# A change to a kernel

A Trainium2 kernel in raw Bass. Each change is traced through the code before it is run; then its result is given, and at the end why.

## The inputs

From the reference program:

~~~python
kernel_name = 'mk_decoder_postln_d4_seqx_r4_2b7e84'
~~~

The reference program's inputs, by name, type and shape:

~~~text
x: float32 [4, 512, 512]
ctx_512: float32 [4, 512, 128]
L0_attn_slope_rate: float32 [16, 1, 1]
L0_attn_W_qkvu: float32 [2048, 512]
L0_attn_W_out: float32 [512, 512]
L0_ffn_gate_w: float32 [512, 8]
L0_ffn_up_w: float32 [512, 2048]
L0_ffn_down_w: float32 [2048, 512]
L0_ffn_expert_weight: float32 [512, 512]
L0_ffn_ln_gamma: float32 [512]
L0_ffn_ln_beta: float32 [512]
L1_attn_qkv_w: float32 [16, 48]
L1_attn_conv_w0: float32 [8, 1, 3, 3]
L1_attn_conv_b0: float32 [8]
L1_attn_conv_w1: float32 [8, 1, 3, 3]
L1_attn_conv_b1: float32 [8]
L1_attn_proj_w: float32 [16, 16]
L1_attn_proj_b: float32 [16]
L1_attn_ln_w: float32 [16]
L1_attn_ln_b: float32 [16]
L1_xattn_Wq: float32 [128, 128]
L1_xattn_Wk: float32 [128, 128]
L1_xattn_gamma_raw: float32 []
L1_ffn_w_gate: float32 [2048, 512]
L1_ffn_w_up: float32 [2048, 512]
L1_ffn_w_down: float32 [512, 2048]
L2_attn_WQ_w: float32 [512, 512]
L2_attn_WQ_b: float32 [512]
L2_attn_WK_w: float32 [512, 512]
L2_attn_WK_b: float32 [512]
L2_attn_WV_w: float32 [512, 512]
L2_attn_WV_b: float32 [512]
L2_attn_WO_w: float32 [512, 512]
L2_attn_WO_b: float32 [512]
L2_xattn_Wq: float32 [512, 512]
L2_xattn_Wkv_expand: float32 [1024, 128]
L2_xattn_Wout: float32 [512, 512]
L2_ffn_gate_weight: float32 [64, 512]
L2_ffn_w_gate: float32 [64, 512, 192]
L2_ffn_w_up: float32 [64, 512, 192]
L2_ffn_w_down: float32 [64, 192, 512]
L3_attn_Wq: float32 [512, 512]
L3_attn_bq: float32 [512]
L3_attn_Wk: float32 [512, 512]
L3_attn_bk: float32 [512]
L3_attn_Wv: float32 [512, 512]
L3_attn_bv: float32 [512]
L3_attn_Wc: float32 [512, 512]
L3_attn_bc: float32 [512]
L3_xattn_W_k: float32 [128, 128]
L3_xattn_b_k: float32 [128]
L3_xattn_ln_gamma: float32 [512]
L3_xattn_ln_beta: float32 [512]
L3_ffn_w1: float32 [2048, 512]
L3_ffn_b1: float32 [2048]
L3_ffn_w2: float32 [512, 2048]
L3_ffn_b2: float32 [512]
~~~

## The kernel

This version passes the check below. Parts that the changes do not touch are left out, as marked.

~~~python
import numpy as np
import concourse.bass as bass
from concourse import mybir
F32 = mybir.dt.float32
BF16 = mybir.dt.bfloat16
F32R = mybir.dt.float32r
U32 = mybir.dt.uint32
I32 = mybir.dt.int32
ALU = mybir.AluOpType
ACT = mybir.ActivationFunctionType
AX = mybir.AxisListType
P = 128
# ... lines 13 to 62 left out
    def start(self, by, out, in_, *key, **kw):
        i, turn = self.n % len(self.sems), self.n // len(self.sems)
        self.n += 1
        if turn:
            if by.met.get(self.sems[i].name, 0) < 16 * turn:
                by.met[self.sems[i].name] = 16 * turn
                by.queue.wait_ge(self.sems[i], 16 * turn)
        by.queue.dma_start(out, in_, **kw).then_inc(self.sems[i], 16)
        self.counted["dma", self.stage, key] = i, 16 * turn + 16
# ... lines 72 to 93 left out
class K:
    def __init__(self, nc, ins, out, counted):
        self.nc, self.ins, self.out = nc, ins, out
# ... lines 97 to 100 left out
        self.sp = Engine(nc, "sp", nc.sync, counted)
        self.dma = Transfers(nc, 24, counted)
# ... lines 103 to 153 left out
        self.dma.stage = label
# ... lines 155 to 161 left out
    def start(self):
        nc, dma, sp, dve, pool = self.nc, self.dma, self.sp, self.dve, self.pool
        self.X = self.alloc([NT, D])
        self.idf = self.alloc([P])
        self.idb = self.alloc([P], BF16)
        self.mq = self.alloc([P], BF16)
        self.mk = self.alloc([P], BF16)
        self.nhalf = self.alloc([32])
        self.st = self.alloc([4, 8])
        self.mv = self.alloc([4, 4])
        self.zb = [self.alloc([D]) for _ in range(4)]
        self.thr = self.alloc([NT])
        self.bsc = self.alloc([8])
        self.mex, self.mrow = self.alloc([2, 3]), self.alloc([2])
        self.base = self.off
        for e in (self.pe, self.act, dve, pool):
            e.begin("start")
        dma.stage = "start"
        self.stages.append("start")
        tmp = self.view(self.base, [3, P])
        dma.start(sp, self.idf, self.ins["c_ident"], "ident")
        dma.start(sp, tmp, self.ins["c_masks"], "masks")
        self.load_x(0)
        dve.wait_ge(dma, "masks")
        nc.vector.tensor_copy(self.idb, tmp[:, 0, :]).then_inc(*dve.done("idb"))
        nc.vector.tensor_copy(self.mq, tmp[:, 1, :]).then_inc(*dve.done("mq"))
        nc.vector.tensor_copy(self.mk, tmp[:, 2, :]).then_inc(*dve.done("mk"))
        nc.gpsimd.memset(self.nhalf, -0.5).then_inc(*pool.done("nhalf"))
    def load_x(self, b):
        self.dma.start(self.sp, self.X[:, 4 * b:4 * b + 4, :], self.ins["x"][b].rearrange("(t p) d -> p t d", p=P), "x", b)
# ... lines 192 to 219 left out
            t = self.tr(b[:, kk, :], self.X[:, i, kk * P:(kk + 1) * P])
        t.then_inc(*self.pe.done("xt", i))
def similarity_parts(k):
    o = k.W - 5000
    k.tCT, k.tW = k.view(o, [4, 512]), k.view(o + 2048, [2, P])
    k.tQK = [k.view(o + 2304 + 512 * j, [512]) for j in range(2)]
    k.tSS = [k.view(o + 3328 + 512 * j, [512]) for j in range(2)]
    k.tw = k.view(o + 4352, [512])
    k.tm8 = k.view(o + 4864, [8])
SIM = 1.0 / (float(np.sqrt(np.float32(32))) * 4)
TICKS = 19
def thresholds_pe(k, ring):
    pe, act, dve, dma = k.pe, k.act, k.dve, k.dma
    for n in range(NT + 1):
        if n < NT:
            b = n // 4
            if n % 4 == 0:
                for j in range(2):
                    r = ring().take("tqk", b, j, by=((act, "tqk", b, j),))
                    pe.wait_ge(dma, "t_ctx", stage="l0attn")
                    pe.wait_ge(dma, "t_w", stage="l0attn")
                    k.mm(r, k.tW[:, j, :], k.tCT[:, b, :], True, True).then_inc(*pe.done("tqk", b, j))
            r = ring().take("ts", n, by=((act, "ts", n),))
            pe.wait_ge(act, "tqk", b, 1, stage=k.thr_stage(4 * b))
            k.mm(r, k.tQK[0][:, n % 4 * P:n % 4 * P + P], k.tQK[1], True, True).then_inc(*pe.done("ts", n))
        if n:
            for j in range(TICKS):
                yield
def thresholds_act(k, ring):
    nc, pe, act, dve = k.nc, k.pe, k.act, k.dve
    for n in range(NT + 1):
        if n < NT:
            b = n // 4
            if n % 4 == 0:
                for j in range(2):
                    act.wait_ge(pe, "tqk", b, j)
                    if b:
                        act.wait_ge(pe, "ts", n - 1, stage=k.thr_stage(n - 1))
                    nc.scalar.activation(k.tQK[j], ring().of("tqk", b, j), ACT.Copy, scale=SIM if j == 0 else 1.0).then_inc(
                        *act.done("tqk", b, j))
            act.wait_ge(pe, "ts", n)
            if n >= 2:
                act.wait_ge(dve, "tfree", n - 2, stage=k.thr_stage(n - 1))
            nc.scalar.activation(k.tSS[n % 2], ring().of("ts", n), ACT.Copy).then_inc(*act.done("ts", n))
        if n:
            for j in range(TICKS):
                yield
def thresholds_dve(k, ring):
    nc, act, dve = k.nc, k.act, k.dve
    for n in range(NT):
        s = k.tSS[n % 2]
        dve.wait_ge(act, "ts", n, stage=k.thr_stage(n))
        dve.settle()
        nc.vector.max(k.tm8, s).then_inc(*dve.done())
        for j in range(TICKS):
            dve.settle()
            nc.vector.match_replace(k.tw, k.tm8, k.tw if j else s, -3.0e38).then_inc(*(dve.done() if j else dve.done("tfree", n)))
            dve.settle()
            nc.vector.max(k.tm8, k.tw).then_inc(*dve.done())
            if j == TICKS - 1:
                dve.settle()
                nc.vector.tensor_copy(k.thr[:, n:n + 1], k.tm8[:, 0:1]).then_inc(*dve.done("thr", n))
            yield
def advance(part, steps):
    for _ in range(steps):
        next(part, None)
BIT_WEIGHTS = ("L1_ffn_w_gate", "L1_ffn_w_up", "L1_ffn_w_down")
def bits_place(k):
    k.bR, k.bO = [k.alloc([512]) for _ in range(3)], [k.alloc([512], BF16) for _ in range(2)]
    k.bpart, k.bones = k.alloc([16]), k.alloc([P])
    k.bD = k.nc.dram_tensor("bit_weights", [3, P, 8192], BF16, kind="Internal").ap()
def bits_sp(k):
    sp, dve, dma = k.sp, k.dve, k.dma
    def leave(g):
        n, c = divmod(g, 32)
        if g >= 0 and c >= 16:
            sp.wait_ge(dve, "bits", g)
            dma.start(sp, k.bD[n, :, 512 * (c - 16):512 * (c - 16) + 512], k.bO[g % 2], "bits out", g)
    for g in range(96):
        n, c = divmod(g, 32)
# ... lines 300 to 305 stand in the diff
    leave(95)
def bits_pe(k, ring):
    for n in range(3):
        for j in range(17):
            yield
        b = ring.take("bmean", n, by=((k.dve, "bmean", n),))
        k.pe.wait_ge(k.dve, "bsum", n)
        k.pe.wait_ge(k.pool, "bones")
        k.mm(b[:, 0:1], k.bones, k.bsc[:, n:n + 1], True, True).then_inc(*k.pe.done("bmean", n))
        for j in range(17):
            yield
def bits_dve(k, ring):
    nc, dve, dma = k.nc, k.dve, k.dma
    for n in range(3):
        for c in range(16):
            g = 32 * n + c
            dve.wait_ge(dma, "bits", g)
            nc.vector.tensor_reduce(k.bpart[:, c:c + 1], k.bR[g % 3], AX.X, ALU.add, apply_absolute_value=True).then_inc(
                *dve.done("bits", g))
            yield
        dve.settle()
        nc.vector.tensor_reduce(k.bsc[:, n:n + 1], k.bpart, AX.X, ALU.add).then_inc(*dve.done("bsum", n))
        yield
        dve.wait_ge(k.pe, "bmean", n)
        nc.vector.tensor_scalar(k.bsc[:, n:n + 1], ring.of("bmean", n)[:, 0:1], 1.0 / (2048 * 512), 1e-5, ALU.mult, ALU.max).then_inc(
            *dve.done("bmean", n))
        dve.wait_ge(dve, "bmean", n)
        nc.vector.reciprocal(k.bsc[:, 4 + n:5 + n], k.bsc[:, n:n + 1]).then_inc(*dve.done("brec", n))
        yield
        dve.wait_ge(dve, "brec", n)
        for c in range(16):
            g = 32 * n + 16 + c
            w, o = k.bR[g % 3], k.bO[g % 2]
            dve.wait_ge(dma, "bits", g)
            nc.vector.tensor_scalar(w, w, k.bsc[:, 4 + n:5 + n], 1.0, ALU.mult, ALU.min).then_inc(*dve.done("scaled", g))
            dve.wait_ge(dve, "scaled", g)
            nc.vector.tensor_scalar(w, w, -1.0, MAGIC, ALU.max, ALU.add).then_inc(*dve.done("rounded", g))
            dve.wait_ge(dve, "rounded", g)
            if c >= 2:
                dve.wait_ge(dma, "bits out", g - 2)
            nc.vector.tensor_scalar(o, w, MAGIC, None, ALU.subtract).then_inc(*dve.done("bits", g))
            yield
def l0_attn(k):
    nc, ins, pe, act, dve, pool, sp, dma = k.nc, k.ins, k.pe, k.act, k.dve, k.pool, k.sp, k.dma
    k.stage("l0attn")
    k.off = k.base
    WQ, WO = k.alloc([4, 2048]), k.alloc([4, 512])
    SQ, SK = k.alloc([4]), k.alloc([16])
    IO, DT, QD = k.alloc([3, P]), k.alloc([16, P]), k.alloc([4, P])
    KD, KD16, EB, BM, eb1 = k.alloc([512]), k.alloc([16]), k.alloc([4, P]), k.alloc([P]), k.alloc([4])
    R, S4, OB = k.banks(0, 3), k.banks(3, 4), k.banks(7, 1)
    XT, QT, KT = ([k.alloc([4, P]) for _ in range(2)] for _ in range(3))
    V, UT = ([k.alloc([4, P]) for _ in range(3)] for _ in range(2))
    QS, KS, O2, ON = ([k.alloc([4, P]) for _ in range(2)] for _ in range(4))
    PT = k.alloc([16, P])
    KV, KVt = k.alloc([4, P]), k.alloc([4, P])
    rs = k.alloc([NT, 4])
    bits_place(k)
    similarity_parts(k)
    assert k.off <= k.W - 5000
    k.ring = R
    k.thr_stage = lambda n: "l0attn" if n < 5 else "l0ffn"
    k.thr_parts = [f(k, lambda: k.ring) for f in (thresholds_pe, thresholds_act, thresholds_dve)]
# ... lines 369 to 394 stand in the diff
                    b = R.take(name, i, by=((act, name, i),))
                    pe.wait_ge(dma, "wq", j)
                    if name == "v":
                        for kk in range(4):
                            t = k.mm(b, XT[i % 2][:, kk, :], WQ[:, kk, 1024:1536], kk == 0, kk == 3)
                    else:
                        b = quad(b)
                        for m in range(4):
                            for kk in range(4):
                                t = k.mm(b[:, m, :], WQ[:, kk, 512 * j + P * m:512 * j + P * m + P], XT[i % 2][:, kk, :], kk == 0,
                                         kk == 3)
                    t.then_inc(*pe.done(name, i))
            elif s == 2:
                pe.wait_ge(act, "q", i)
                pe.wait_ge(act, "k", i)
                b = [quad(S4.take("s", i, g, by=((dve, "pt", i, g),))) for g in range(4)]
                for m in range(4):
                    for g in range(4):
                        t = k.mm(b[g][:, m, :], KT[i % 2][four[g], m, :], QT[i % 2][four[g], m, :], True, True)
                        if m == 3:
                            t.then_inc(*pe.done("s", i, g))
                b = quad(R.take("kn", i, by=((act, "kn", i),)))
                for m in range(4):
                    t = k.tr(b[:, m, :], KT[i % 2][:, m, :])
                t.then_inc(*pe.done("kn", i))
            elif s == 3:
                ob = quad(OB.take("o", i, by=((dve, "on", i),)))
                if i % 4:
                    pe.wait_ge(pool, "qs", i)
                    pe.wait_ge(*(pool, "kv", i - 1) if (i - 1) % 4 else (dve, "kvm", i - 1))
                    for m in range(4):
                        t = k.mm(ob[:, m, :], KV[:, m, :], QS[i % 2][:, m, :], m == 0, False)
                    t.then_inc(*pe.done("inter", i))
                if i % 4 != 3:
                    b = quad(R.take("kv", i, by=((dve, "kvm", i),)))
                    pe.wait_ge(pool, "ks", i)
                    pe.wait_ge(act, "v", i)
                    for m in range(4):
                        t = k.mm(b[:, m, :], KS[i % 2][:, m, :], V[i % 3][:, m, :], True, True)
                    t.then_inc(*pe.done("kv", i))
                pe.wait_ge(dve, "pt", i, 3)
                pe.wait_ge(act, "v", i)
                for m in range(4):
                    for g in range(4):
                        t = k.mm(ob[four[g], m, :], V[i % 3][:, m, four[g]], PT[:, 4 * m + g, :], i % 4 == 0 and m == 0, m == 3)
                t.then_inc(*pe.done("o", i))
            else:
                b = R.take("ss", i, by=((dve, "ms", i),))
                pe.wait_ge(pool, "ss", i)
                pe.wait_ge(pool, "bones")
                k.mm(b[:, 0:1], O2[i % 2][:, 0, :], k.bones[:, 0:1], True, True).then_inc(*pe.done("ss", i))
                b = R.take("y", i, by=((dve, "z", i),))
                pe.wait_ge(dve, "on", i)
                pe.wait_ge(dma, "wo")
                for kk in range(4):
                    t = k.mm(b, ON[i % 2][:, kk, :], WO[:, kk, :], kk == 0, kk == 3)
                t.then_inc(*pe.done("y", i))
    def scalar():
        part = k.thr_parts[1]
        act.wait_ge(dve, "decays")
        nc.scalar.activation(DT, DT, ACT.Exp).then_inc(*act.done("DT"))
        nc.scalar.activation(QD, QD, ACT.Exp).then_inc(*act.done("QD"))
        nc.scalar.activation(KD16, KD16, ACT.Exp).then_inc(*act.done("KD16"))
        nc.scalar.activation(eb1, eb1, ACT.Exp).then_inc(*act.done("eb1"))
        for s, i in skew(NT, LAGS):
            if s == 0:
# ... lines 461 to 467 stand in the diff
                act.wait_ge(pe, "q", i)
                nc.scalar.activation(QT[i % 2], quad(R.of("q", i)), ACT.Silu).then_inc(*act.done("q", i))
                act.wait_ge(pe, "k", i)
                nc.scalar.activation(KT[i % 2], quad(R.of("k", i)), ACT.Silu).then_inc(*act.done("k", i))
                act.wait_ge(pe, "v", i)
                act.wait_ge(pe, "o", i - 3)
                nc.scalar.activation(V[i % 3], quad(R.of("v", i)), ACT.Copy).then_inc(*act.done("v", i))
                act.wait_ge(pe, "u", i)
                act.wait_ge(dve, "on", i - 3)
                nc.scalar.activation(UT[i % 3], quad(R.of("u", i)), ACT.Copy).then_inc(*act.done("u", i))
            elif s == 2:
                act.wait_ge(pe, "kn", i)
                act.wait_ge(pe, "o", i - 2)
                nc.scalar.activation(KS[i % 2], quad(R.of("kn", i)), ACT.Copy).then_inc(*act.done("kn", i))
            elif s == 3:
                act.wait_ge(pe, "o", i)
                act.wait_ge(pe, "ss", i - 2)
                nc.scalar.activation(O2[i % 2], quad(OB.of("o", i)), ACT.Square).then_inc(*act.done("sq", i))
    def vector():
        part = k.thr_parts[2]
        bits = bits_dve(k, R)
        for name in ("slope_q", "slope_k", "c_iota", "c_block"):
            dve.wait_ge(dma, name)
        for h in range(16):
            nc.vector.tensor_scalar(DT[:, h, :], IO[:, 1, :], SK[:, h:h + 1], -1.0, ALU.mult, ALU.mult).then_inc(*dve.done())
        for m in range(4):
            nc.vector.tensor_scalar(QD[:, m, :], IO[:, 0, :], SQ[:, m:m + 1], -1.0, ALU.mult, ALU.mult).then_inc(*dve.done())
        nc.vector.tensor_scalar(KD16, SK, IO[:, 2, 0:1], -1.0, ALU.mult, ALU.mult).then_inc(*dve.done())
        nc.vector.tensor_scalar(eb1, SQ, -128.0, None, ALU.mult).then_inc(*dve.done("decays"))
        dve.wait_ge(act, "KD16")
        nc.vector.tensor_copy(KD.rearrange("p (h d) -> p h d", d=32), KD16.unsqueeze(2).to_broadcast([P, 16, 32])).then_inc(
            *dve.done("KD"))
        dve.wait_ge(act, "eb1")
        for m in range(4):
# ... lines 502 to 510 stand in the diff
                dve.wait_ge(act, "DT")
                dve.wait_ge(pe, "o", i - 1)
                for g in range(4):
                    dve.wait_ge(pe, "s", i, g)
                    nc.vector.tensor_tensor(pv[:, g], quad(S4.of("s", i, g)), dv[:, g], ALU.mult).then_inc(*dve.done("pt", i, g))
            elif s == 3:
                if i % 4 != 3:
                    dve.wait_ge(pe, "kv", i)
                    if i % 4 == 0:
                        dve.wait_ge(pe, "inter", i - 1)
                    elif i % 4 == 2:
                        dve.wait_ge(pool, "kv", i - 1)
                    nc.vector.tensor_tensor(KVt if i % 4 else KV, quad(R.of("kv", i)), mask, ALU.mult).then_inc(*dve.done("kvm", i))
                dve.wait_ge(act, "sq", i)
                dve.wait_ge(act, "u", i)
                dve.wait_ge(pe, "y", i - 2)
                nc.vector.tensor_tensor(ON[i % 2], quad(OB.of("o", i)), UT[i % 3], ALU.mult).then_inc(*dve.done("on", i))
            elif s == 4:
                dve.wait_ge(pe, "ss", i)
                nc.vector.tensor_scalar(rs[:, i, 1:2], R.of("ss", i)[:, 0:1], 1.0 / 512, 1e-6, ALU.mult, ALU.add).then_inc(
                    *dve.done("ms", i))
                dve.wait_ge(pe, "y", i)
                dve.wait_ge(pool, "rms", i)
                nc.vector.scalar_tensor_tensor(out=k.zb[i % 4], in0=R.of("y", i), scalar=rs[:, i, 2:3], in1=k.X[:, i, :],
                                               op0=ALU.mult, op1=ALU.add).then_inc(*dve.done("z", i))
                k.norm(i)
    def gpsimd():
        nc.gpsimd.memset(k.bones, 1.0).then_inc(*pool.done("bones"))
        for s, i in skew(NT, LAGS):
            if s == 2:
                pool.wait_ge(act, "q", i)
                pool.wait_ge(act, "QD")
                pool.wait_ge(pe, "o", i - 2)
                nc.gpsimd.tensor_tensor(QS[i % 2], QT[i % 2], QD, ALU.mult).then_inc(*pool.done("qs", i))
                pool.wait_ge(act, "kn", i)
                pool.wait_ge(dve, "KD")
                nc.gpsimd.tensor_tensor(KS[i % 2], KS[i % 2], quad(KD), ALU.mult).then_inc(*pool.done("ks", i))
            elif s == 3:
                if i % 4 in (1, 2):
                    pool.wait_ge(dve, "EB")
                    pool.wait_ge(dve, "kvm", i)
                    pool.wait_ge(pe, "inter", i)
                    nc.gpsimd.tensor_tensor(KV, KV, EB, ALU.mult).then_inc(*pool.done("kve", i))
                    pool.wait_ge(pool, "kve", i)
                    nc.gpsimd.tensor_tensor(KV, KV, KVt, ALU.add).then_inc(*pool.done("kv", i))
                pool.wait_ge(act, "sq", i)
                nc.gpsimd.tensor_tensor(O2[i % 2][:, 0:2, :], O2[i % 2][:, 0:2, :], O2[i % 2][:, 2:4, :], ALU.add).then_inc(
                    *pool.done("ss+", i))
                pool.wait_ge(pool, "ss+", i)
                nc.gpsimd.tensor_tensor(O2[i % 2][:, 0, :], O2[i % 2][:, 0, :], O2[i % 2][:, 1, :], ALU.add).then_inc(
                    *pool.done("ss", i))
            elif s == 4:
                pool.wait_ge(dve, "ms", i)
                nc.gpsimd.tensor_tensor(rs[:, i, 2:3], rs[:, i, 1:2], k.nhalf[:, 0:1], ALU.pow).then_inc(*pool.done("rms", i))
                k.norm_rstd(i)
    loads()
    tensor()
    scalar()
    vector()
    gpsimd()
def split3(k, key, parts, x, res):
    nc, dve = k.nc, k.dve
    nc.vector.tensor_copy(parts[0], x).then_inc(*dve.done(*key, "hi"))
    dve.wait_ge(dve, *key, "hi")
    nc.vector.tensor_tensor(res, x, parts[0], ALU.subtract).then_inc(*dve.done(*key, "r1"))
    dve.wait_ge(dve, *key, "r1")
    nc.vector.tensor_copy(parts[1], res).then_inc(*dve.done(*key, "mid"))
    dve.wait_ge(dve, *key, "mid")
    nc.vector.tensor_tensor(res, res, parts[1], ALU.subtract).then_inc(*dve.done(*key, "r2"))
    dve.wait_ge(dve, *key, "r2")
    nc.vector.tensor_copy(parts[2], res).then_inc(*dve.done(*key))
def l0_xattn(k):
    nc, ins, pe, act, dve, pool, sp, dma = k.nc, k.ins, k.pe, k.act, k.dve, k.pool, k.sp, k.dma
    k.stage("l0xattn")
    k.off = k.base
    CX = k.alloc([NT, P])
    KS = [k.alloc([8, 512], BF16) for _ in range(2)]
    VA = [k.alloc([4, 8, 32]) for _ in range(2)]
    kst = k.alloc([8, P], BF16)
    kres = k.alloc([P])
# ... lines 591 to 775 left out
    def gpsimd():
# ... lines 777 to 785 left out
        for what, i, j in order():
# ... lines 787 to 795 left out
            elif what == "qsplit":
                part = [qv[:, :, r, :] for r in range(6)]
# ... lines 798 to 802 left out
                nc.gpsimd.tensor_copy(part[0], sc).then_inc(*pool.done("qhi", i))
                pool.wait_ge(pool, "qhi", i)
                nc.gpsimd.tensor_tensor(res, sc, part[0], ALU.subtract).then_inc(*pool.done("qr1", i))
                nc.gpsimd.tensor_copy(part[1], part[0]).then_inc(*pool.done())
                nc.gpsimd.tensor_copy(part[4], part[0]).then_inc(*pool.done())
                pool.wait_ge(pool, "qr1", i)
                nc.gpsimd.tensor_copy(part[2], res).then_inc(*pool.done("qmid", i))
                pool.wait_ge(pool, "qmid", i)
                nc.gpsimd.tensor_tensor(res, res, part[2], ALU.subtract).then_inc(*pool.done("qr2", i))
                nc.gpsimd.tensor_copy(part[3], part[2]).then_inc(*pool.done())
                pool.wait_ge(pool, "qr2", i)
                nc.gpsimd.tensor_copy(part[5], res).then_inc(*pool.done("qparts", i))
# ... lines 815 to 821 left out
def l0_ffn(k):
    nc, ins, pe, act, dve, pool, sp, dma = k.nc, k.ins, k.pe, k.act, k.dve, k.pool, k.sp, k.dma
# ... lines 824 to 876 left out
    def tensor():
        for what, n in order():
# ... lines 879 to 901 left out
            elif what == "ticks":
                advance(k.thr_parts[0], n)
# ... lines 904 to 915 left out
    def scalar():
        for what, n in order():
# ... lines 918 to 930 left out
            elif what == "ticks":
                advance(k.thr_parts[1], n)
# ... lines 933 to 937 left out
    def vector():
        for what, n in order():
# ... lines 940 to 959 left out
            elif what == "ticks":
                advance(k.thr_parts[2], n)
# ... lines 962 to 985 left out
def l1_attn(k):
    nc, ins, pe, act, dve, pool, sp, dma = k.nc, k.ins, k.pe, k.act, k.dve, k.pool, k.sp, k.dma
# ... lines 988 to 1046 left out
    def loads():
        for e in (act, dve, pool, pe):
            sp.wait_ge(e, *{"act": ("yt", NJ - 1, 1), "dve": ("attn", NJ - 1), "pool": ("a2", NJ - 1), "pe": ("bt", NJ - 1, 1)}[e.name])
        for a, n in zip(k.l1_next, ("c_windows", "ctx_T", "L1_xattn_W", "L1_gamma")):
# ... lines 1051 to 1342 left out
def l1_xattn(k):
    nc, ins, pe, act, dve, pool, sp, dma = k.nc, k.ins, k.pe, k.act, k.dve, k.pool, k.sp, k.dma
# ... lines 1345 to 1371 left out
    def loads():
        dma.start(sp, k.HM, ins["c_hadamard"], "hm")
        for n, w in enumerate((k.WG, k.WU, k.WD)):
            dma.start(sp, w.rearrange("p a b -> p (a b)"), k.bD[n], "bits", n)
# ... lines 1376 to 1491 left out
    nc, ins, pe, act, dve, pool, sp, dma = k.nc, k.ins, k.pe, k.act, k.dve, k.pool, k.sp, k.dma
# ... lines 1493 to 1703 left out
    sp, dve, dma = k.sp, k.dve, k.dma
# ... lines 1705 to 1726 left out
    nc, dve, dma = k.nc, k.dve, k.dma
# ... lines 1728 to 1756 left out
def route_place(k, spare, pairs, wide, big):
    at = [0] * len(spare)
    def part(n, *shape):
# ... lines 1760 to 1762 left out
    k.rC = part(0, 354)
    k.rTRI = k.rC[:, 0:2 * P].rearrange("p (a b) -> p a b", a=2)
    k.rFIRST, k.rTOK, k.rIO = k.rC[:, 256:320], k.rC[:, 320:336], k.rC[:, 336:354]
    k.rsm, k.rS8, k.rT8, k.rIX = ([part(0, 8) for _ in range(2)] for _ in range(4))
    k.rPAY = [part(0, 8, 2) for _ in range(2)]
    k.rWR = part(1, 4, NE)
    k.rEE, k.rRW = ([part(1, NE) for _ in range(2)] for _ in range(2))
    k.rMM, k.rSC, k.rCU = ([part(2, NE) for _ in range(2)] for _ in range(3))
    k.rREST, k.rNZ = part(2, NE), part(2, NE)
    k.rPF, k.rEX = part(3, 3, NE), part(3, 2, 8).rearrange("p a (b c) -> p a b c", b=2)
# ... lines 1773 to 1779 left out
    pe, act, dve, dma = k.pe, k.act, k.dve, k.dma
# ... lines 1781 to 1824 left out
    nc, pe, act, dve, pool, dma = k.nc, k.pe, k.act, k.dve, k.pool, k.dma
# ... lines 1826 to 1888 left out
        nc.vector.tensor_copy(PF[:, 2, :], ring.of("before")[:, 0:NE]).then_inc(*dve.done("before"))
# ... lines 1890 to 1918 left out
    dve, pool, dma = k.dve, k.pool, k.dma
# ... lines 1920 to 1925 left out
def l2_attn(k):
    nc, ins, pe, act, dve, pool, sp, dma = k.nc, k.ins, k.pe, k.act, k.dve, k.pool, k.sp, k.dma
# ... lines 1928 to 1935 left out
    QT, KT, V, OT = ([k.alloc([4, 512]) for _ in range(2)] for _ in range(4))
# ... lines 1937 to 2010 left out
    def loads():
# ... lines 2012 to 2015 left out
        part = ternary_sp(k)
        for what, n in order():
            if what == "ternary":
                next(part, None)
# ... lines 2020 to 2034 left out
            elif (what, n) == ("k", 15):
                sp.wait_ge(pe, "k", 15)
                dma.start(sp, WK[:, 0, :], ins["L2_xattn_k"], "w_k", 1)
                for b in range(3):
                    dma.start(sp, CT[b], ins["ctx_T"][:, b, :], "ct", b)
            elif (what, n) == ("v", 15):
                sp.wait_ge(pe, "v", 15)
                dma.start(sp, WV[:, 0, :], ins["L2_xattn_v"], "w_v", 1)
                dma.start(sp, CT[3], ins["ctx_T"][:, 3, :], "ct", 3)
# ... lines 2044 to 2046 left out
    def tensor():
        part = ternary_pe(k, R)
        for what, n in order():
            b, u = divmod(n, 16)
            if what == "ternary":
                next(part, None) if n >= LOADED else None
# ... lines 2053 to 2155 left out
    def scalar():
        act.wait_ge(dma, "w_bq", 0)
        act.wait_ge(dma, "w_bk", 0)
        for what, n in order():
# ... lines 2160 to 2165 left out
            elif what in ("q", "k"):
# ... lines 2167 to 2169 left out
                to = (QT if what == "q" else KT)[b % 2][:, m, :]
                if b >= 4:
                    nc.scalar.activation(to, R.of(what, n), ACT.Copy).then_inc(*act.done(what, n))
                else:
                    nc.scalar.activation(to, R.of(what, n), ACT.Identity, bias=(BQ if what == "q" else BK)[:, m:m + 1]).then_inc(
# ... lines 2175 to 2189 left out
    def vector():
# ... lines 2191 to 2193 left out
        part = ternary_dve(k, R)
        for what, n in order():
            b, u = divmod(n, 16)
            if what == "ternary":
                next(part, None) if n >= LOADED else None
# ... lines 2199 to 2266 left out
def l3_attn(k):
    nc, pe, act, dve, pool, dma = k.nc, k.pe, k.act, k.dve, k.pool, k.dma
# ... lines 2269 to 2277 left out
    XT, QT, KT, V = (list(two) for two in zip(first, second))
# ... lines 2279 to 2436 left out
def l2_ffn(k):
    nc, ins, pe, act, dve, pool, sp, dma = k.nc, k.ins, k.pe, k.act, k.dve, k.pool, k.sp, k.dma
    k.stage("l2ffn")
    k.off = k.base
    XD, YD, TW, EB = k.mXD, k.mYD, k.mTW, k.mEB
# ... lines 2442 to 2574 left out
    def vector():
# ... lines 2576 to 2578 left out
        for what, n in blocks():
            if what == "up":
# ... lines 2581 to 2584 left out
                for to, of in ((h[:, n % 2, :], slice(0, P)), (h[:, 2, c:c + 64], slice(P, 192))):
                    nc.vector.scalar_tensor_tensor(out=to, in0=up[:, of], scalar=TV[:, n:n + 1], in1=SG[n % 2][:, of], op0=ALU.mult,
# ... lines 2587 to 2641 left out
def l3_xattn(k):
    nc, ins, pe, act, dve, pool, sp, dma = k.nc, k.ins, k.pe, k.act, k.dve, k.pool, k.sp, k.dma
# ... lines 2644 to 2648 left out
    KT = [k.alloc([512]) for _ in range(2)]
# ... lines 2650 to 2658 left out
    def loads():
        for w, n in ((CT, "ctx_T"), (WK, "L3_xattn_W_k"), (bk, "L3_xattn_b_k"), (GB, "L3_xattn_ln")):
# ... lines 2661 to 2663 left out
    def tensor():
        for s, i in skew(NT, LAGS):
            b = i // 4
            if s == 0:
                if i % 4 == 0:
                    r = R.take("kt", b, by=((act, "kt", b),))
                    pe.wait_ge(dma, "ctx_T")
# ... lines 2671 to 2766 left out
    nc, ins, pe, act, dve, pool, sp, dma = k.nc, k.ins, k.pe, k.act, k.dve, k.pool, k.sp, k.dma
# ... lines 2768 to 2882 left out
def layout(a):
# ... lines 2884 to 2896 left out
    d["c_iota"] = np.stack([i + 1 + 0 * j, np.where(i >= j, i - j, 1e30), 127 - j + 0 * i], 1).astype(f)
    d["c_block"] = (i // 32 == j // 32).astype(f)
    s = np.asarray(a["L0_attn_slope_rate"]).reshape(16)
    d["slope_k"] = rep(s, P, 16)
    d["slope_q"] = np.ascontiguousarray(np.repeat(s.reshape(4, 4).T, 32, axis=0))
# ... lines 2902 to 2905 left out
def layout_rest(a, d, T, rep, f):
# ... lines 2907 to 2932 left out
    d["ctx_T"] = np.ascontiguousarray(np.asarray(a["ctx_512"]).transpose(2, 0, 1))
# ... lines 2934 to 2936 left out
    d["L1_xattn_W"] = np.stack([T(a["L1_xattn_Wq"]), T(a["L1_xattn_Wk"])], 1)
# ... lines 2938 to 2980 left out
        k.dma.stage = "out"
# ... lines 2982 to 2990 left out
        ins = {name[3:]: nc.dram_tensor(name, v.shape, mybir.dt.from_np(v.dtype), kind="ExternalInput").ap()
               for name, v in arrays.items()}
# ... lines 2993 to 2997 left out
~~~

## The check

Each version is built for the chip and then run in the instruction-level simulator with its race detector on. The run must end, and the outputs must be finite and agree with the reference within bounds. A version can fail by a data race, a semaphore race, a deadlock, NaN or inf, wrong values, a read of memory that it has not written, or a refusal by the build. The simulator fills memory that was never written with NaN and refuses most reads of bytes that still belong to an earlier tile. The race detector takes semaphore waits and drains, with what follows from them, as order. Queue order serves between TensorE's matmuls and transposes, except in the row-tile case below; on another engine it does not order a compute instruction's write after an earlier compute instruction's read, whatever the distance. It also counts as data races, when nothing orders them, two engines on one PSUM bank and 32-partition quadrant, reads included; two matmuls from different row tiles of one tiling mode into one bank and quadrant; and two Pool instructions in which different Q7 cores both read or both write the same 16 partitions, the cores being counted from each operand's start partition. A wait on an engine's compute instruction covers its earlier compute instructions. Most reads of SBUF or PSUM bytes last written under another tensor's name are refused, padding included.

## Change 1, to the kernel above

~~~diff
--- before.py
+++ after.py
@@ -300,6 +300,8 @@
         w = rows(k.ins[BIT_WEIGHTS[n]])
         c %= 16
         sp.wait_ge(dve, "bits", g - 3)
+        if g in (4, 8, 12):
+            k.load_x(g // 4)
         dma.start(sp, k.bR[g % 3], w[:, c, :] if n == 2 else w[:, c // 4, c % 4 * 512:c % 4 * 512 + 512], "bits", g)
         leave(g - 2)
     leave(94)
@@ -369,26 +371,24 @@
     LAGS = (0, 1, 2, 3, 4)
     four = [slice(32 * g, 32 * g + 32) for g in range(4)]
     def loads():
+        for name, to in (("slope_q", SQ), ("slope_k", SK), ("c_iota", IO), ("c_block", BM)):
+            dma.start(act, to, ins[name], name)
+        dma.start(act, k.tW, ins["L1_xattn_W"], "t_w")
         w = rows(ins["L0_attn_W_qkvu"])
         for j in range(4):
             dma.start(sp, WQ[:, :, 512 * j:512 * j + 512], w[:, :, 512 * j:512 * j + 512], "wq", j)
+        dma.start(sp, k.tCT, ins["ctx_T"], "t_ctx")
         dma.start(sp, WO, rows(ins["L0_attn_W_out"]), "wo")
-        for b in range(1, 4):
-            k.load_x(b)
-        dma.start(sp, k.tCT, ins["ctx_T"], "t_ctx")
-        dma.start(sp, k.tW, ins["L1_xattn_W"], "t_w")
-        for name, to in (("slope_q", SQ), ("slope_k", SK), ("c_iota", IO), ("c_block", BM)):
-            dma.start(sp, to, ins[name], name)
         bits_sp(k)
     def tensor():
         part = k.thr_parts[0]
         bits = bits_pe(k, R)
         for s, i in skew(NT, LAGS):
-            advance(bits, 1 + (s < 2))
+            advance(bits, 0 if i == 0 and s < 2 else 1 + (s < 2))
             if s == 0:
                 pe.wait_ge(dma, "x", i // 4, stage="l0attn" if i >= 4 else "start")
                 k.turn(i, R, act)
-                advance(part, 4)
+                advance(part, 8 if i == 1 else 4 * (i > 1))
             elif s == 1:
                 pe.wait_ge(act, "xt", i)
                 for j, name in enumerate("qkvu"):
@@ -461,7 +461,7 @@
                 act.wait_ge(pe, "xt", i)
                 act.wait_ge(pe, "u", i - 2)
                 nc.scalar.activation(XT[i % 2], quad(R.of("xt", i)), ACT.Copy).then_inc(*act.done("xt", i))
-                advance(part, 4)
+                advance(part, 8 if i == 1 else 4 * (i > 1))
             elif s == 1:
                 act.wait_ge(pe, "kn", i - 2)
                 act.wait_ge(pool, "qs", i - 2)
@@ -502,9 +502,9 @@
             nc.vector.tensor_scalar(EB[:, m, :], BM, eb1[:, m:m + 1], None, ALU.mult).then_inc(*dve.done("EB"))
         mask = BM.unsqueeze(1).to_broadcast([P, 4, P])
         for s, i in skew(NT, LAGS):
-            advance(bits, 1 + (s < 2))
+            advance(bits, 0 if i == 0 and s < 2 else 1 + (s < 2))
             if s == 0:
-                advance(part, 4)
+                advance(part, 8 if i == 1 else 4 * (i > 1))
             elif s == 2:
                 pv = PT.rearrange("p (m g) n -> p g m n", g=4)
                 dv = DT.rearrange("p (m g) n -> p g m n", g=4)
~~~

### Trace

1. The hunks in order.
   - `bits_sp`: at g = 4, 8, 12 `k.load_x(g // 4)` is issued after `sp.wait_ge(dve, "bits", g - 3)`. It fills `X[:, 4:16]`.
   - `loads`: five transfers (SQ, SK, IO, BM, tW) move to the ACT queue, tCT moves before WO, and the x loads leave.
   - PE: the bits advance is 0 for (s<2, i=0), and the thresholds advance is 0 at i=0, 8 at i=1, then 4.
   - ACT: the same threshold change.
   - DVE: both changes. Ring R (3 banks) sees a new take order.

2. Do the part totals still come out? Thresholds had 16·4 = 64 and now have 0+8+14·4 = 64, equal on PE, ACT and DVE. Bits had 16·(2+2+1+1+1) = 112 and now have 108. `bits_dve` yields 16+1+1+16 = 34 per weight, 102 in all, and `bits_pe` yields 17+17 = 34 per weight, also 102. 108 covers 102, so all 96 chunks are handled, and `leave(94)` and `leave(95)` find their producers.

3. Do PE and DVE still meet at bmean? PE emits bmean n in step 18+34n. DVE emits bsum in step 17+34n and waits for bmean in step 18+34n. Both engines use the same advance expression at the same loop point, so the step falls in the same (s, i) item. PE needs bsum, which is at the latest in the same DVE advance and ahead of DVE's bmean wait. The bank PE takes for bmean was last held by an entry of an earlier item, and its reader stands in an earlier item of its engine. Taking R in the new order creates no cycle.

4. SP against PE for x. PE waits for x 1 at item (0,4), x 2 at (0,8) and x 3 at (0,12). SP issues x 1 after DVE bits 1, x 2 after bits 5 and x 3 after bits 9, which are DVE steps 2, 6 and 10. The body of `skew` is not printed. With the lags 0..4 and one new tile a trip, the DVE steps are: trip 0 gives 0, trip 1 gives 2 from (0,1) and 0 from (1,0), trip 2 gives 2+2+1, trip 3 gives 2+2+1+1. The sums are 0, 2, 7, 13. Step 2 is reached in trip 1, step 6 in trip 2, step 10 in trip 3.

5. Could DVE be held before step 10 by something that needs x 1? In trips 1 to 3 DVE waits for chunk transfers, `act "ts"`, `pe "s"` of tile 0 and 1, and tile 0's kv, o, sq and u. All of these come from PE items with i ≤ 3, which need only x 0. The chunk transfers 0 to 9 need bits up to 6, so each is issued after an earlier step. The cycle SP–DVE–PE does not close. For the last load, g = 12 needs bits 9 in trip 3 while PE asks nine trips later.

6. First threshold step, now in item (0,1). PE runs `turn(1)`, then takes tqk 0, tqk 1, ts 0 and ts 1. With three banks, if the xt take comes first, ts 0 reuses xt 1's bank and ts 1 reuses tqk 0's. ACT copies XT of tile 1 before its advance, then both tqk, then ts 0 and ts 1. PE's ts 0 waits for act tqk 0,1, which ACT issues without needing a later PE result. DVE's first tick waits for `act "ts", 0`. ACT needs DVE first at n = 2 (tick 20, `tfree` 0), and DVE gives that in tick 1. No cycle arises from the batch of eight, since all eight ticks belong to n = 0 on DVE.

7. Are the stage names right? Before and after, `load_x(1..3)` runs with `dma.stage` set by `k.stage("l0attn")`, and PE asks `"l0attn" if i >= 4`. The five ACT transfers carry the same stage too; PE asks t_ctx and t_w with `stage="l0attn"`. Thresholds n < 5 belong to l0attn, and 64 ticks reach n = 3 on DVE, with n = 4 on PE and ACT, unchanged.

8. Completion semaphores. The issue counter is shared: ident, masks, x 0 are 0..2, the ACT five are 3..7, wq 8..11, tCT 12, WO 13, bits 0..3 are 14..17, x 1 is 18, bits 4..7 are 19..22, x 2 is 23, bits 8 is number 24 on semaphore 0. Could SP reuse semaphore 3 while slope_q, issued by ACT, is in flight? `start` makes the issuing engine wait for `16 * turn`, and `met` belongs to that engine, so SP emits its own wait ≥ 16 before number 27. The Trainium skill's DMA page states that only the full 16 means all data landed and that transfers sharing a semaphore in flight confuse the count; here they are never in flight together. DVE's `wait ≥ 16` for slope_q can only be met first by that transfer.

9. Do reads rest on SP order that is now gone? DVE waits by name for slope_q, slope_k, c_iota and c_block, and PE waits for both t_ctx and t_w. DVE reads `k.X[:, i, :]` after `pe "y", i`, which follows PE's x wait in its program. Each read has its own chain.

10. What do the moved writes overwrite? SQ, SK, IO and BM lie past WQ and WO, and tW is at W-5000+2048; `tmp` at base has only 384 words, none of them past WQ. So an early ACT transfer touches none of the bytes the start copies read. WQ is still the first transfer on SP. Whether `k.stage` orders it after those copies is in left-out lines, but that order is not altered by the diff. `X[:, 4:16]` has no earlier writer, and `norm` of tiles 0..3 concerns other tiles.

11. Legality: ACT may issue a plain transfer through HWDGE, with no cast. The ACT transfers stand ahead of `act.wait_ge(dve, "decays")`, because `loads()` is traced before `scalar()`. In the reverse order DVE and ACT would block each other; they do not here.

12. bR and bO: the reload at g still follows `bits g-3`, and x lies between that wait and the chunk transfer, which weakens nothing. bO keeps `"bits out", g - 2`.

13. Weighing: the riskiest access is the late x load, behind DVE progress and asked for by PE. It is closed by `sp.wait_ge(dve, "bits", g - 3)` needing only DVE steps of trips 1 to 3. Next is the semaphore shared by two issuing queues, closed by the per-engine `16 * turn` wait. The forecast is a pass, with residual doubt in the unprinted `skew`, `turn` and stage code.

Verdict before the run: it passes the check (chance of passing: 87 in 100).

### Result

The version passed the check. It also gave the right result on a Trainium2 chip.

## Why change 1 passed

A near version deadlocked:

~~~text
DeadlockException: Deadlock detected!
simulate(): machine quiescent with 6 timeline(s) still parked — deadlock:
  Core 0: SP waits for DVE, DVE waits for SP.
  Core 0: SP is stuck at I-91 (DMACopy, kernel.py:70): l0attn_dve_done (Sem130) is 0 and must be >= 28. DVE I-2630 (TensorScalarPtr, kernel.py:492) would add 1, but comes 2 instructions after I-2628, where DVE is stuck; 534 more instructions would add to it.
  Core 0: DVE is stuck at I-2628 (EventSemaphore, just before kernel.py:492): dma12_landed (Sem112) is 0 and must be >= 112. SP I-91 (DMACopy, kernel.py:70) would add 16, but SP is stuck at it; 40 more instructions would add to it.
[cut]
~~~

From that version to this one:

~~~diff
--- before.py
+++ after.py
@@ -372,4 +372,7 @@
     four = [slice(32 * g, 32 * g + 32) for g in range(4)]
     def loads():
+        for name, to in (("slope_q", SQ), ("slope_k", SK), ("c_iota", IO), ("c_block", BM)):
+            dma.start(act, to, ins[name], name)
+        dma.start(act, k.tW, ins["L1_xattn_W"], "t_w")
         w = rows(ins["L0_attn_W_qkvu"])
         for j in range(4):
@@ -449,7 +452,4 @@
     def scalar():
         part = k.thr_parts[1]
-        for name, to in (("slope_q", SQ), ("slope_k", SK), ("c_iota", IO), ("c_block", BM)):
-            dma.start(act, to, ins[name], name)
-        dma.start(act, k.tW, ins["L1_xattn_W"], "t_w")
         act.wait_ge(dve, "decays")
         nc.scalar.activation(DT, DT, ACT.Exp).then_inc(*act.done("DT"))
~~~

`Transfers.start` fixes a transfer's semaphore and target at trace time, from one counter shared by all issuing queues: `i, turn = self.n % len(self.sems), self.n // len(self.sems)`, with 24 semaphores.

In the passing version the ACT transfers are traced first in `loads()`. `slope_q` is number 3: semaphore 3, turn 0, target 16, no wait before issue.

In the near version the same calls stood in `scalar()`, traced after `bits_sp(k)`. Ahead of `slope_q` came 3 start transfers, 4 wq, tCT, WO, 96 chunks, 3 x loads and 48 "bits out", 156 in all. Number 156 is semaphore 12, turn 6, so ACT first waits for 96 and DVE for 112, the message's `dma12_landed ... >= 112`.

Semaphore 12's first user is number 12, chunk 3 on SP. It waits for `bits` 0, DVE's 28th increment (16 DT, 4 QD, KD16, decays, KD, 4 EB, then `bits` 0), the message's `>= 28`. DVE reaches that only after `slope_q`. The cycle closes although ACT issues the transfers ahead of its `decays` wait. The deciding rule comes from the code, and the message confirms it.

The trace in hindsight. The forecast was right. Step 8 decided it: its numbering (ACT transfers 3..7, chunk 8 as number 24) recounts correctly and gives `slope_q` target 16. It used the count to ask about reuse by SP and about which transfer meets DVE's `wait ≥ 16`, and did not ask what a late number would do to DVE's first wait. Step 11 looked at the order of `loads()` and `scalar()` only for the `decays` wait, and step 13 ranked the x load as riskiest. Steps 4 and 5 rested on the unprinted `skew`, step 6 on the unprinted `turn`, and step 10 on the left-out part of `k.stage`. The pass settles these doubts for the simulator, and the right result on the chip agrees.

To carry over. When a DMA start is moved to another queue and all queues share a counter that hands out semaphores and targets in trace order, recompute the number at its new place in the trace. Then check that no earlier user of that semaphore waits for the transfer's consumer.
